# Order of the ScalarE work in the first-tile loop: weight split, activation split and pair-matrix split

A Trainium2 kernel in raw Bass, reviewed for correctness before it was run.

## The reference

~~~python
import numpy as np
import jax
import jax.numpy as jnp
def _softmax(x, axis=-1):
    return jax.nn.softmax(x, axis=axis)
def _gelu(x):
    return jax.nn.gelu(x, approximate=True)
def _silu(x):
    return jax.nn.silu(x)
def _sigmoid(x):
    return jax.nn.sigmoid(x)
def _layernorm(x, axis=-1, eps=1e-05):
    m = jnp.mean(x, axis=axis, keepdims=True)
    v = jnp.var(x, axis=axis, keepdims=True)
    return (x - m) / jnp.sqrt(v + eps)
def _scatter_add(tgt, idx, src, axis=0):
    return tgt.at[idx].add(src)
def _segment_sum(src, seg, n):
    return jax.ops.segment_sum(src, seg, n)
kernel_name = 'mk_rec_standalone_d1_rec_r8_8d88cc'
def setup_inputs(seed: int=0):
    np.random.seed(seed)
    _w = jnp.asarray
    def _rec_inputs():
        import jax
        import jax.numpy as jnp
        _rk = jax.random.key(seed)
        r_x = -0.000125008 + 0.999885 * jax.random.normal(jax.random.fold_in(_rk, 1), (2048, 32, 64), jnp.float32)
        return r_x
    r_x = _rec_inputs()
    def _L0_rec_setup():
        import jax, jax.numpy as jnp
        import numpy as np
        B, N_FEAT, D = (2048, 32, 64)
        HID1, HID2, HOF = (1024, 512, 64)
        OUT = 1
        N_PAIRS = N_FEAT * (N_FEAT - 1) // 2
        EPS = 1e-05
        def _batchnorm(h, g, beta):
            m = jnp.mean(h, axis=0)
            v = jnp.var(h, axis=0)
            return g * (h - m) * jax.lax.rsqrt(v + EPS) + beta
        _IU, _JU = np.triu_indices(N_FEAT, k=1)
        key = jax.random.key(seed)
        ks = jax.random.split(key, 16)
        s = 0.02
        return {'x': jax.random.normal(ks[0], (B, N_FEAT, D), dtype=jnp.float32), 'W1': jax.random.normal(ks[1], (N_FEAT * D, HID1), dtype=jnp.float32) * s, 'b1': jnp.zeros((HID1,), jnp.float32), 'g1': jnp.ones((HID1,), jnp.float32), 'beta1': jnp.zeros((HID1,), jnp.float32), 'W2': jax.random.normal(ks[2], (HID1, HID2), dtype=jnp.float32) * s, 'b2': jnp.zeros((HID2,), jnp.float32), 'g2': jnp.ones((HID2,), jnp.float32), 'beta2': jnp.zeros((HID2,), jnp.float32), 'W3': jax.random.normal(ks[3], (HID2, HOF), dtype=jnp.float32) * s, 'b3': jnp.zeros((HOF,), jnp.float32), 'Wc': jax.random.normal(ks[4], (HOF + N_PAIRS, OUT), dtype=jnp.float32) * s, 'bc': jnp.zeros((OUT,), jnp.float32)}
    _L0_rec_all = _L0_rec_setup()
    _L0_rec_in = {k: v for k, v in _L0_rec_all.items() if k in ('W1', 'b1', 'g1', 'beta1', 'W2', 'b2', 'g2', 'beta2', 'W3', 'b3', 'Wc', 'bc')}
    del _L0_rec_all
    return {'r_x': r_x, 'L0_rec_W1': _L0_rec_in['W1'], 'L0_rec_b1': _L0_rec_in['b1'], 'L0_rec_g1': _L0_rec_in['g1'], 'L0_rec_beta1': _L0_rec_in['beta1'], 'L0_rec_W2': _L0_rec_in['W2'], 'L0_rec_b2': _L0_rec_in['b2'], 'L0_rec_g2': _L0_rec_in['g2'], 'L0_rec_beta2': _L0_rec_in['beta2'], 'L0_rec_W3': _L0_rec_in['W3'], 'L0_rec_b3': _L0_rec_in['b3'], 'L0_rec_Wc': _L0_rec_in['Wc'], 'L0_rec_bc': _L0_rec_in['bc']}
def reference(r_x, L0_rec_W1, L0_rec_b1, L0_rec_g1, L0_rec_beta1, L0_rec_W2, L0_rec_b2, L0_rec_g2, L0_rec_beta2, L0_rec_W3, L0_rec_b3, L0_rec_Wc, L0_rec_bc):
    import jax
    import jax.numpy as jnp
    def _L0_rec_ref(x, W1, b1, g1, beta1, W2, b2, g2, beta2, W3, b3, Wc, bc):
        import jax, jax.numpy as jnp
        import numpy as np
        B, N_FEAT, D = (2048, 32, 64)
        HID1, HID2, HOF = (1024, 512, 64)
        OUT = 1
        N_PAIRS = N_FEAT * (N_FEAT - 1) // 2
        EPS = 1e-05
        def _batchnorm(h, g, beta):
            m = jnp.mean(h, axis=0)
            v = jnp.var(h, axis=0)
            return g * (h - m) * jax.lax.rsqrt(v + EPS) + beta
        _IU, _JU = np.triu_indices(N_FEAT, k=1)
        gram = jnp.einsum('bnd,bmd->bnm', x, x)
        pairs = gram[:, _IU, _JU]
        flat = x.reshape(x.shape[0], -1)
        h = _batchnorm(jax.nn.relu(flat @ W1 + b1), g1, beta1)
        h = _batchnorm(jax.nn.relu(h @ W2 + b2), g2, beta2)
        hof = h @ W3 + b3
        inter = jnp.concatenate([hof, pairs], axis=1)
        return inter @ Wc + bc
    y = _L0_rec_ref(r_x, L0_rec_W1, L0_rec_b1, L0_rec_g1, L0_rec_beta1, L0_rec_W2, L0_rec_b2, L0_rec_g2, L0_rec_beta2, L0_rec_W3, L0_rec_b3, L0_rec_Wc, L0_rec_bc)
    return y
_drawn_inputs = setup_inputs
def setup_inputs(seed=0):
    import zlib
    import numpy as np
    out = dict(_drawn_inputs(seed))
    spreads = {'L0_rec_b1': (0.0, 2.0),
     'L0_rec_g1': (1.0, 0.6),
     'L0_rec_beta1': (0.0, 2.0),
     'L0_rec_b2': (0.0, 2.0),
     'L0_rec_g2': (1.0, 0.6),
     'L0_rec_beta2': (0.0, 0.8),
     'L0_rec_b3': (0.0, 2.0)}
    factors = {'L0_rec_W1': 2.777, 'L0_rec_W2': 2.77, 'L0_rec_W3': 2.716}
    for name, (base, spread) in spreads.items():
        noise = np.random.default_rng([zlib.crc32(name.encode()), seed]).standard_normal(out[name].shape)
        drawn = base * np.exp(spread * noise) if base else spread * noise
        out[name] = jnp.asarray(drawn.astype(out[name].dtype))
    for name, factor in factors.items():
        out[name] = (out[name] * factor).astype(out[name].dtype)
    return out
~~~

## The kernel before

This version deadlocked:

~~~text
DeadlockException: Deadlock detected!
simulate(): machine quiescent with 19 timeline(s) still parked — deadlock:
  core 0 I-1212: parked on SemWait { wait: SyncWait { sync_type: semaphore, id: 116, ant_name: Some("x_hi"), wait_mode: sem_ge_imm, wait_value: Some(1), wait_reg: None }, receive_overhead_ns: 12 }
  core 0 I-225: parked on SemWait { wait: SyncWait { sync_type: semaphore, id: 118, ant_name: Some("w_hi"), wait_mode: sem_ge_imm, wait_value: Some(2), wait_reg: None }, receive_overhead_ns: 35 }
  core 0 I-227: parked on DeviceAcquire { device: Engine { engine: Pool, component: WAIT_STAGE }, role: OTHER, parts: DeviceParts { mask: 65535, mode: 0 } }
  core 0 I-2994: parked on SemWait { wait: SyncWait { sync_type: semaphore, id: 116, ant_name: Some("x_hi"), wait_mode: sem_ge_imm, wait_value: Some(1), wait_reg: None }, receive_overhead_ns: 7 }
  core 0 I-2995: parked on DeviceAcquire { device: Engine { engine: DVE, component: WAIT_STAGE }, role: OTHER, parts: DeviceParts { mask: 65535, mode: 0 } }
  core 0 I-2996: parked on DeviceAcquire { device: Engine { engine: DVE, component: WAIT_STAGE }, role: OTHER, parts: DeviceParts { mask: 65535, mode: 0 } }
  core 0 I-2998: parked on DeviceAcquire { device: Engine { engine: DVE, component: WAIT_STAGE }, role: OTHER, parts: DeviceParts { mask: 65535, mode: 0 } }
  core 0 I-3000: parked on DeviceAcquire { device: Engine { engine: DVE, component: WAIT_STAGE }, role: OTHER, parts: DeviceParts { mask: 65535, mode: 0 } }
[cut]
~~~

~~~python
import concourse.bass as bass
from concourse import mybir
from contextlib import ExitStack
FP32 = mybir.dt.float32
FP32R = mybir.dt.float32r
ALU = mybir.AluOpType
ACT = mybir.ActivationFunctionType
AX = mybir.AxisListType
P = 128
B, NF, D = 2048, 32, 64
F = NF * D
H1, H2, HO = 1024, 512, 64
EPS = 1e-5
NT = 512
TILES = B // NT
KT = F // P
DK = P // NF
HALF = H1 // 2
MT = HALF // P
K2 = H1 // P
M2 = H2 // P
XT_SLOTS = 8
HL_SLOTS = 4
W_STAGE = 4
BLKS = NT // 32
COLS = B // P
LAG = HL_SLOTS
TURNED_EARLY = KT // 2
def build(nc, x, W1, b1, g1, beta1, W2, b2, g2, beta2, W3, b3, Wc, bc, out):
    ctx = ExitStack()
    with ctx:
        def sb(name, shape, dt=FP32):
            return ctx.enter_context(nc.sbuf_tensor(name, shape, dt))
        def sem(name):
            return ctx.enter_context(nc.semaphore(name))
        w_hl = sb("w_hl", [P, KT, 2, HALF], FP32R)
        x_hl = sb("x_hl", [P, HL_SLOTS, 2, NT], FP32R)
        xT = sb("xT", [P, XT_SLOTS, NT])
        x_raw = sb("x_raw", [P, BLKS, NT])
        h1 = sb("h1", [P, K2, TILES, NT])
        w_raw = sb("w_raw", [P, W_STAGE, HALF])
        h2 = x_raw[:, :, :].rearrange("p (m t) (q n j) -> p m (t q) n j", m=M2, n=TILES, j=32)
        pair_sum = h1[:, K2 - 1, :, :].rearrange("p t (q n j) -> p (t q) n j", n=TILES, j=32)
        pair_prod = h1[:, K2 - 2, :, :]
        ident = sb("ident", [P, P])
        ones = sb("ones", [P, P])
        c_raw = sb("c_raw", [P, NF])
        c_mask = sb("c_mask", [P, DK])
        c_full = sb("c_full", [P, NF, DK])
        c_hl = sb("c_hl", [P, 2, P], FP32R)
        NPAR = 3 * K2 + 3 * M2
        par_rows = sb("par_rows", [NPAR, P])
        par = sb("par", [P, NPAR])
        b1_c, g1_c, be1_c = (par[:, i * K2:(i + 1) * K2] for i in range(3))
        b2_c, g2_c, be2_c = (par[:, 3 * K2 + i * M2:3 * K2 + (i + 1) * M2] for i in range(3))
        w3 = sb("w3", [P, M2, HO])
        w3p = sb("w3p", [P, HO])
        wc_b = sb("wc_b", [P, HO])
        b3_b = sb("b3_b", [P, HO])
        bc_b = sb("bc_b", [P, 1])
        w3c = sb("w3c", [P, M2])
        k3 = sb("k3", [P, 1])
        kc = sb("kc", [P, 1])
        st1 = sb("st1", [P, K2, TILES, 6])
        st2 = sb("st2", [P, M2, TILES, 6])
        mv1 = sb("mv1", [P, K2, 2])
        mv2 = sb("mv2", [P, M2, 2])
        ve = sb("ve", [P, K2])
        sd = sb("sd", [P, K2])
        r0 = sb("r0", [P, K2])
        nt = sb("nt", [P, K2])
        a1 = sb("a1", [P, K2])
        c1 = sb("c1", [P, K2])
        b2f = sb("b2f", [P, M2])
        a2 = sb("a2", [P, M2])
        v2 = sb("v2", [P, M2])
        s2 = sb("s2", [P, M2])
        s2s = sb("s2s", [P, 1])
        y_pair = sb("y_pair", [P, COLS])
        y_sb = sb("y_sb", [P, COLS])
        ps = [ctx.enter_context(nc.psum_tensor(f"ps{i}", [P, NT], FP32)) for i in range(8)]
        ps_y, ps_m = ps[6], ps[7]
        ps_par = ps_m[:, 0:NPAR]
        ps_b2 = ps_m[:, 64:64 + M2]
        ps_k = ps_m[:, 96:97]
        x_loaded = sem("x_loaded")
        w_loaded = [sem(f"w_loaded{i}") for i in range(W_STAGE)]
        w2b_loaded = sem("w2b_loaded")
        c_loaded = sem("c_loaded")
        par_loaded = sem("par_loaded")
        l3_loaded = sem("l3_loaded")
        y_stored = sem("y_stored")
        pool_set = sem("pool_set")
        par_turned = sem("par_turned")
        par_ready = sem("par_ready")
        c_split = sem("c_split")
        c_built = sem("c_built")
        turned = sem("turned")
        x_hi = sem("x_hi")
        x_lo = sem("x_lo")
        w_hi = sem("w_hi")
        w_lo = sem("w_lo")
        pe_steps = sem("pe_steps")
        m_done = sem("m_done")
        prod_done = sem("prod_done")
        sum_done = sem("sum_done")
        h1_ready = sem("h1_ready")
        st1_done = sem("st1_done")
        yp_done = sem("yp_done")
        yp_saved = sem("yp_saved")
        ve_ready = sem("ve_ready")
        sd_ready = sem("sd_ready")
        a1_ready = sem("a1_ready")
        w2_hi = sem("w2_hi")
        w2_lo = sem("w2_lo")
        h_hi = sem("h_hi")
        h_lo = sem("h_lo")
        pe_steps2 = sem("pe_steps2")
        b2_done = sem("b2_done")
        b2_ready = sem("b2_ready")
        m2_done = sem("m2_done")
        h2_ready = sem("h2_ready")
        v2_ready = sem("v2_ready")
        s2_ready = sem("s2_ready")
        y_done = sem("y_done")
        y_ready = sem("y_ready")
        dve_chain = sem("dve_chain")
        x_v = x.rearrange("(n j g) i d -> n j g (i d)", n=TILES, j=32)
        w1_v = W1.rearrange("(i t e) n -> t i e n", t=KT, e=DK)
        steps = TILES * KT
        VE = [K2 // 2, K2 // 2, M2 - 1, 1]
        def turned_slot(s, k):
            if s == 0 and k >= XT_SLOTS:
                return h1[:, MT + (k - XT_SLOTS) // TILES, (k - XT_SLOTS) % TILES, :]
            return xT[:, k % XT_SLOTS, :]
        def load_x(eng, n, quarters):
            for q in quarters:
                eng.dma_start(x_raw[32 * q:32 * q + 32, :, :],
                              x_v[n, :, :, q * NT:(q + 1) * NT]).then_inc(x_loaded, 16)
        def reload_x(eng, u, n, quarters):
            eng.wait_ge(turned, u * KT)
            load_x(eng, n, quarters)
        def by_rows(tile):
            return tile.rearrange("p (g j) -> p g j", j=32)
        block = ctx.enter_context(nc.Block())
        @block.sync
        def _(sp):
            def load_w1(s, k):
                if s or k >= W_STAGE:
                    sp.wait_ge(w_hi, s * KT + k - W_STAGE + 1)
                    sp.wait_ge(w_lo, s * KT + k - W_STAGE + 1)
                sp.dma_start(w_raw[:, k % W_STAGE, :],
                             w1_v[k, :, :, s * HALF:(s + 1) * HALF]).then_inc(w_loaded[k % W_STAGE], 16)
            for s in range(2):
                if s == 0:
                    load_x(sp, 0, (0, 1))
                for k in range(KT):
                    load_w1(s, k)
                    if k == TURNED_EARLY + W_STAGE:
                        reload_x(sp, s * TILES + 1, 1, (0, 1))
                with sp.Fori(2, TILES) as n:
                    reload_x(sp, n + s * TILES, n, (0, 1))
                if s == 0:
                    reload_x(sp, TILES, 0, (0, 1))
            for k in range(K2 // 2):
                sp.wait_ge(w_hi, KT + KT - W_STAGE + k + 1)
                sp.wait_ge(w_lo, KT + KT - W_STAGE + k + 1)
                sp.dma_start(w_raw[:, k, :], W2[k * P:(k + 1) * P, :]).then_inc(w_loaded[k], 16)
            sp.wait_ge(x_hi, 2 * steps)
            sp.wait_ge(x_lo, 2 * steps)
            sp.dma_start(xT[:, 0:K2 // 2, :],
                         W2[H1 // 2:H1, :].rearrange("(k p) n -> p k n", p=P)).then_inc(w2b_loaded, 16)
            sp.wait_ge(y_ready, 1)
            sp.dma_start(out.rearrange("(p c) o -> p (c o)", c=COLS), y_sb[:, :]).then_inc(y_stored, 16)
            sp.wait_ge(y_stored, 16)
        @block.gpsimd
        def _(pool):
            pool.memset(c_raw[:, :], 0.0).then_inc(pool_set, 1)
            pool.memset(ident[:, :], 0.0).then_inc(pool_set, 1)
            pool.memset(ones[:, :], 1.0).then_inc(pool_set, 1)
            pool.wait_ge(pool_set, 3)
            pool.affine_select(out=ident[:, :], in_=ident[:, :], compare_op=ALU.not_equal, fill=1.0, base=0,
                               pattern=[[-1, P]], channel_multiplier=1).then_inc(pool_set, 1)
            for s in range(2):
                for k in range(KT):
                    pool.wait_ge(w_loaded[k % W_STAGE], 16 * (s * KT // W_STAGE + k // W_STAGE + 1))
                    pool.wait_ge(w_hi, s * KT + k + 1)
                    if s:
                        pool.wait_ge(pe_steps, steps - KT + k + 1)
                    pool.tensor_tensor(w_hl[:, k, 1, :], w_raw[:, k % W_STAGE, :],
                                       w_hl[:, k, 0, :].bitcast(FP32), ALU.subtract).then_inc(w_lo, 1)
        @block.scalar
        def _(act):
            load_x(act, 0, (2, 3))
            act.wait_ge(pool_set, 1)
            for i in range(NF - 1):
                at = HO + i * (2 * NF - i - 1) // 2
                src = Wc[at:at + NF - 1 - i, :].rearrange("a o -> o a").to_broadcast([DK, NF - 1 - i])
                act.dma_start(c_raw[DK * i:DK * i + DK, i + 1:NF], src).then_inc(c_loaded, 16)
            for i, v in enumerate((b1, g1, beta1)):
                act.dma_start(par_rows[i * K2:(i + 1) * K2, :],
                              v.rearrange("(m p) -> m p", p=P)).then_inc(par_loaded, 16)
            for i, v in enumerate((b2, g2, beta2)):
                act.dma_start(par_rows[3 * K2 + i * M2:3 * K2 + (i + 1) * M2, :],
                              v.rearrange("(m p) -> m p", p=P)).then_inc(par_loaded, 16)
            act.dma_start(w3[:, :, :], W3.rearrange("(m p) h -> p m h", p=P)).then_inc(l3_loaded, 16)
            act.dma_start(wc_b[:, :], Wc[0:HO, :].rearrange("a o -> o a").to_broadcast([P, HO])).then_inc(l3_loaded, 16)
            act.dma_start(b3_b[:, :], b3.rearrange("(o a) -> o a", o=1).to_broadcast([P, HO])).then_inc(l3_loaded, 16)
            act.dma_start(bc_b[:, :], bc.rearrange("(o a) -> o a", o=1).to_broadcast([P, 1])).then_inc(l3_loaded, 16)
            def hi_of_w1(s, k):
                act.wait_ge(w_loaded[k % W_STAGE], 16 * (s * KT // W_STAGE + k // W_STAGE + 1))
                if s:
                    act.wait_ge(pe_steps, steps - KT + k + 1)
                act.copy(w_hl[:, k, 0, :], w_raw[:, k % W_STAGE, :]).then_inc(w_hi, 1)
            def hi_of_x(s, u, k, n_next, first=False):
                act.wait_ge(turned, u * KT + k + 1)
                if not (first and k < HL_SLOTS):
                    act.wait_ge(pe_steps, u * KT + k - HL_SLOTS + 1)
                act.copy(x_hl[:, k % HL_SLOTS, 0, :], turned_slot(s, k)).then_inc(x_hi, 1)
                if k == TURNED_EARLY + 1 and n_next is not None:
                    reload_x(act, u + 1, n_next, (2, 3))
            def relu1(s, u, n):
                for m in range(MT):
                    if m < MT - 1:
                        act.wait_ge(m_done, (u - 1) * (MT - 1) + m + 1)
                    else:
                        act.wait_ge(pe_steps, u * KT)
                    act.activation(h1[:, s * MT + m, n, :], ps[m][:, :], ACT.Relu,
                                   bias=b1_c[:, s * MT + m:s * MT + m + 1]).then_inc(h1_ready, 1)
            def tile1(s, u, n, n_next):
                for k in range(KT):
                    if k == HL_SLOTS - 1:
                        relu1(s, u, n - 1)
                    hi_of_x(s, u, k, n_next)
            for s in range(2):
                for k in range(KT):
                    if s and k == HL_SLOTS - 1:
                        relu1(0, TILES, TILES - 1)
                    hi_of_w1(s, k)
                    if s == 0 and k == 0:
                        act.wait_ge(c_built, 1)
                        act.copy(c_hl[:, 0, :], c_full[:, :, :].rearrange("p j e -> p (j e)")).then_inc(c_split, 1)
                    hi_of_x(s, s * TILES, k, 1, first=(s == 0))
                if s == 0:
                    act.wait_ge(par_ready, 1)
                else:
                    act.wait_ge(yp_saved, 1)
                with act.Fori(1, TILES - 1) as n:
                    tile1(s, n + s * TILES, n, n + 1)
                tile1(s, (s + 1) * TILES - 1, TILES - 1, None if s else 0)
            def root(n):
                act.wait_ge(ve_ready, n + 1)
                act.activation(sd[:, 0:VE[n]], ve[:, 0:VE[n]], ACT.Sqrt).then_inc(sd_ready, 1)
            def hi_of_w2(k):
                act.wait_ge(a1_ready, 1 + k // (K2 // 2))
                if k < K2 // 2:
                    act.wait_ge(w_loaded[k], 16 * (2 * KT // W_STAGE + 1))
                    act.wait_ge(pe_steps, 2 * steps - KT + K2)
                    src = w_raw[:, k, :]
                else:
                    act.wait_ge(w2b_loaded, 16)
                    src = xT[:, k - K2 // 2, :]
                act.activation(w_hl[:, k, 0, :], src, ACT.Copy, scale=a1[:, k:k + 1]).then_inc(w2_hi, 1)
            def hi_of_h1(n, k, first):
                if first:
                    act.wait_ge(pe_steps, 2 * steps - KT + K2 + k + 1)
                    if k >= K2 // 2:
                        act.wait_ge(h1_ready, 2 * TILES * MT)
                else:
                    act.wait_ge(pe_steps2, (n - 1) * K2 + k + 1)
                act.copy(w_hl[:, K2 + k, 0, :], h1[:, k, n, :]).then_inc(h_hi, 1)
            def relu2(n):
                for m in range(M2):
                    if m < M2 - 1:
                        act.wait_ge(m2_done, n * (M2 - 1) + m + 1)
                    else:
                        act.wait_ge(pe_steps2, (n + 1) * K2)
                    act.activation(h2[:, m, :, n, :], by_rows(ps[m][:, :]), ACT.Relu, bias=b2f[:, m:m + 1]).then_inc(h2_ready, 1)
            root(0)
            for k in range(K2 // 2):
                hi_of_w2(k)
            for k in range(K2 // 2):
                hi_of_h1(0, k, True)
            relu1(1, 2 * TILES, TILES - 1)
            for k in range(K2 // 2, K2):
                hi_of_h1(0, k, True)
            root(1)
            for k in range(K2 // 2, K2):
                hi_of_w2(k)
            act.wait_ge(b2_ready, 1)
            with act.Fori(1, TILES) as n:
                for k in range(K2):
                    if k == K2 - 1:
                        relu2(n - 1)
                    hi_of_h1(n, k, False)
            for m in range(M2):
                act.wait_ge(m2_done, (TILES - 1) * (M2 - 1) + m + 1)
                act.activation(h2[:, m, :, TILES - 1, :], by_rows(ps[m][:, :]), ACT.Relu, bias=b2f[:, m:m + 1]).then_inc(h2_ready, 1)
                if m >= M2 - 2:
                    root(m - M2 + 4)
        @block.tensor
        def _(pe):
            pe.wait_ge(pool_set, 4)
            pe.wait_ge(par_loaded, 96)
            pe.transpose(ps_par, par_rows[:, :], ident[0:NPAR, 0:NPAR]).then_inc(par_turned, 1)
            def three(acc, w_hi_ap, w_lo_ap, x_hi_ap, x_lo_ap, start, stop):
                pe.matmul(acc, w_hi_ap, x_hi_ap, start=start, stop=False)
                pe.matmul(acc, w_hi_ap, x_lo_ap, start=False, stop=False)
                return pe.matmul(acc, w_lo_ap, x_hi_ap, start=False, stop=stop)
            def step1(s, u, k, first_in_sweep):
                hi, lo = x_hl[:, k % HL_SLOTS, 0, :], x_hl[:, k % HL_SLOTS, 1, :]
                pe.wait_ge(x_hi, u * KT + k + 1)
                pe.wait_ge(x_lo, u * KT + k + 1)
                if first_in_sweep:
                    pe.wait_ge(w_hi, s * KT + k + 1)
                    pe.wait_ge(w_lo, s * KT + k + 1)
                for m in range(MT):
                    if k == 0 and not (s == 0 and first_in_sweep):
                        pe.wait_ge(h1_ready, (u - 1) * MT + m + 1)
                    cols = slice(m * P, (m + 1) * P)
                    mm = three(ps[m][:, :], w_hl[:, k, 0, cols], w_hl[:, k, 1, cols], hi, lo, k == 0, k == KT - 1)
                    if k == KT - 1 and m < MT - 1:
                        mm.then_inc(m_done, 1)
                if s == 0:
                    if first_in_sweep and k == 0:
                        pe.wait_ge(c_split, 2)
                    if not (first_in_sweep and k < 2):
                        pe.wait_ge(prod_done, u * KT + k - 1)
                    mm = three(ps[4 + k % 2][:, :], c_hl[:, 0, :], c_hl[:, 1, :], hi, lo, True, True)
                mm.then_inc(pe_steps, 1)
            for s in range(2):
                for k in range(KT):
                    step1(s, s * TILES, k, True)
                    if s and k == 7:
                        pe.wait_ge(sum_done, TILES * (KT - 1))
                        for c in range(COLS):
                            mm = pe.matmul(ps_y[:, c:c + 1], pair_sum[:, c, :, :].rearrange("p n j -> p (n j)"),
                                           ones[:, 0:1], start=True, stop=True)
                        mm.then_inc(yp_done, 1)
                with pe.Fori(1, TILES) as n:
                    for k in range(KT):
                        step1(s, n + s * TILES, k, False)
            def step2(n, k, first, m_from=0, m_to=M2):
                pe.wait_ge(h_hi, n * K2 + k + 1)
                pe.wait_ge(h_lo, n * K2 + k + 1)
                if first:
                    pe.wait_ge(w2_hi, k + 1)
                    pe.wait_ge(w2_lo, k + 1)
                for m in range(m_from, m_to):
                    if k == 0:
                        if first:
                            pe.wait_ge(h1_ready, (2 * TILES - 1) * MT + m + 1)
                        else:
                            pe.wait_ge(h2_ready, (n - 1) * M2 + m + 1)
                    cols = slice(m * P, (m + 1) * P)
                    mm = three(ps[m][:, :], w_hl[:, k, 0, cols], w_hl[:, k, 1, cols],
                               w_hl[:, K2 + k, 0, :], w_hl[:, K2 + k, 1, :], k == 0, k == K2 - 1)
                    if k == K2 - 1 and (m < M2 - 1 or m_from):
                        mm.then_inc(m2_done, 1)
                    elif m == M2 - 1 and not m_from:
                        mm.then_inc(pe_steps2, 1)
            for k in range(K2):
                step2(0, k, True)
                if k == K2 // 2:
                    pe.wait_ge(a1_ready, 2)
                    for m in range(M2):
                        for kk in range(K2):
                            w = w_raw[:, kk, m * P:(m + 1) * P] if kk < K2 // 2 else \
                                xT[:, kk - K2 // 2, m * P:(m + 1) * P]
                            mm = pe.matmul(ps_b2[:, m:m + 1], w, c1[:, kk:kk + 1], start=(kk == 0), stop=(kk == K2 - 1))
                    mm.then_inc(b2_done, 1)
            with pe.Fori(1, TILES - 1) as n:
                for k in range(K2):
                    step2(n, k, False)
            for m in range(M2):
                for k in range(K2):
                    step2(TILES - 1, k, False, m, m + 1)
            pe.wait_ge(yp_saved, 1)
            for m in range(M2):
                pe.wait_ge(v2_ready, 1 if m < M2 - 1 else 2)
                for c in range(COLS):
                    mm = pe.matmul(ps_y[:, c:c + 1], h2[:, m, c, :, :].rearrange("p n j -> p (n j)"), v2[:, m:m + 1],
                                   start=(m == 0 and c == 0), stop=(m == M2 - 1), skip_group_check=True)
            mm.then_inc(y_done, 1)
            pe.wait_ge(s2_ready, 1)
            pe.matmul(ps_k, ones[:, :], s2s[:, :], start=True, stop=True).then_inc(y_done, 1)
        @block.vector
        def _(dve):
            chain = [0]
            def link(ins):
                chain[0] += 1
                ins.then_inc(dve_chain, 1)
                dve.wait_ge(dve_chain, chain[0])
            def build_c():
                dve.wait_ge(pool_set, 4)
                link(dve.tensor_reduce(c_mask[:, :], ident[:, :].rearrange("p (i e) -> p e i", e=DK), AX.X, ALU.max))
                dve.wait_ge(c_loaded, 16 * (NF - 1))
                for e in range(DK):
                    last = dve.tensor_scalar(c_full[:, :, e], c_raw[:, :], c_mask[:, e:e + 1], None, ALU.mult)
                last.then_inc(c_built, 1)
                dve.wait_ge(c_split, 1)
                dve.tensor_tensor(c_hl[:, 1, :], c_full[:, :, :].rearrange("p j e -> p (j e)"),
                                  c_hl[:, 0, :].bitcast(FP32), ALU.subtract).then_inc(c_split, 1)
            def turn(s, u, k):
                if k == 0:
                    dve.wait_ge(x_loaded, (u + 1) * 64)
                dve.transpose(turned_slot(s, k),
                              x_raw[:, :, :].rearrange("p b (i d) -> p b i d", d=D)[:, :, :, DK * k:DK * k + DK]
                              ).then_inc(turned, 1)
            def lo_of_x(s, u, k, first=False):
                dve.wait_ge(x_hi, u * KT + k + 1)
                if not (first and k < HL_SLOTS):
                    dve.wait_ge(pe_steps, u * KT + k - HL_SLOTS + 1)
                dve.tensor_tensor(x_hl[:, k % HL_SLOTS, 1, :], turned_slot(s, k),
                                  x_hl[:, k % HL_SLOTS, 0, :].bitcast(FP32), ALU.subtract).then_inc(x_lo, 1)
            def product(n, k):
                dve.wait_ge(pe_steps, n * KT + k + 1)
                dst = pair_sum[:, :, n, :] if k == 0 else by_rows(pair_prod[:, k % 4, :])
                dve.tensor_tensor(dst, by_rows(ps[4 + k % 2][:, :]), by_rows(turned_slot(0, k)),
                                  ALU.mult).then_inc(prod_done, 1)
            def add_up(n, k):
                dve.wait_ge(prod_done, n * KT + k + 1)
                if k >= 2:
                    dve.wait_ge(sum_done, n * (KT - 1) + k - 1)
                dve.tensor_tensor(pair_sum[:, :, n, :], pair_sum[:, :, n, :], by_rows(pair_prod[:, k % 4, :]),
                                  ALU.add).then_inc(sum_done, 1)
            def stats1(s, u, n, m):
                dve.wait_ge(h1_ready, (u - 1) * MT + m + 1)
                dve.bn_stats(st1[:, s * MT + m, n, :], h1[:, s * MT + m, n, :]).then_inc(st1_done, 1)
            def steps_of(s, u, n, first=False, last=False):
                for k in range(KT):
                    if k < LAG and (s == 0 and not first or s == 1 and first):
                        product(n - 1, KT + k - LAG)
                    elif k >= LAG and s == 0:
                        product(n, k - LAG)
                    lo_of_x(s, u, k, first and s == 0)
                    for kk in (2 * k + 1, 2 * k + 2):
                        if kk < KT:
                            turn(s, u, kk)
                    if k == KT - 1 and not last:
                        turn(s, u + 1, 0)
                    if k <= LAG and (s == 0 and not first or s == 1 and first):
                        add_up(n - 1, KT + k - LAG - 1)
                    elif k >= LAG + 2 and s == 0:
                        add_up(n, k - LAG - 1)
                    if HL_SLOTS <= k < HL_SLOTS + MT:
                        if not first:
                            stats1(s, u, n - 1, k - HL_SLOTS)
                        elif s:
                            stats1(s - 1, u, TILES - 1, k - HL_SLOTS)
                    if first and s == 0 and k == 0:
                        build_c()
            def fold_scale(g, be, mv, a, c, lo, hi, batch):
                w = hi - lo
                dve.tensor_scalar(ve[:, 0:w], mv[:, lo:hi, 1], EPS, None, ALU.add).then_inc(ve_ready, 1)
                dve.wait_ge(sd_ready, batch + 1)
                link(dve.reciprocal(r0[:, 0:w], sd[:, 0:w]))
                link(dve.tensor_tensor(nt[:, 0:w], r0[:, 0:w], r0[:, 0:w], ALU.mult))
                link(dve.tensor_tensor(nt[:, 0:w], nt[:, 0:w], ve[:, 0:w], ALU.mult))
                link(dve.tensor_scalar(nt[:, 0:w], nt[:, 0:w], -0.5, 1.5, ALU.mult, ALU.add))
                link(dve.tensor_tensor(nt[:, 0:w], nt[:, 0:w], r0[:, 0:w], ALU.mult))
                link(dve.tensor_tensor(a[:, lo:hi], nt[:, 0:w], g[:, lo:hi], ALU.mult))
                link(dve.tensor_tensor(nt[:, 0:w], mv[:, lo:hi, 0], a[:, lo:hi], ALU.mult))
                return dve.tensor_tensor(c[:, lo:hi], be[:, lo:hi], nt[:, 0:w], ALU.subtract)
            def lo_of_w2(k):
                dve.wait_ge(w2_hi, k + 1)
                src = w_raw[:, k, :] if k < K2 // 2 else xT[:, k - K2 // 2, :]
                dve.scalar_tensor_tensor(w_hl[:, k, 1, :], src, a1[:, k:k + 1], w_hl[:, k, 0, :].bitcast(FP32),
                                         ALU.mult, ALU.subtract).then_inc(w2_lo, 1)
            def lo_of_h1(n, k):
                dve.wait_ge(h_hi, n * K2 + k + 1)
                dve.tensor_tensor(w_hl[:, K2 + k, 1, :], h1[:, k, n, :], w_hl[:, K2 + k, 0, :].bitcast(FP32),
                                  ALU.subtract).then_inc(h_lo, 1)
            for s in range(2):
                if s == 0:
                    turn(0, 0, 0)
                steps_of(s, s * TILES, s * TILES, first=True)
                if s == 0:
                    dve.wait_ge(par_turned, 1)
                    dve.tensor_copy(par[:, :], ps_par).then_inc(par_ready, 1)
                    dve.wait_ge(l3_loaded, 64)
                    for m in range(M2):
                        link(dve.tensor_tensor(w3p[:, :], w3[:, m, :], wc_b[:, :], ALU.mult))
                        link(dve.tensor_reduce(w3c[:, m:m + 1], w3p[:, :], AX.X, ALU.add))
                    link(dve.tensor_tensor(w3p[:, :], b3_b[:, :], wc_b[:, :], ALU.mult))
                    link(dve.tensor_reduce(k3[:, :], w3p[:, :], AX.X, ALU.add))
                    link(dve.tensor_tensor(k3[:, :], k3[:, :], bc_b[:, :], ALU.add))
                else:
                    dve.wait_ge(yp_done, 1)
                    dve.tensor_copy(y_pair[:, :], ps_y[:, 0:COLS]).then_inc(yp_saved, 1)
                with dve.Fori(1, TILES - s) as n:
                    steps_of(s, n + s * TILES, n)
            steps_of(1, 2 * TILES - 1, TILES - 1, last=True)
            dve.wait_ge(st1_done, TILES * MT)
            for m in range(MT):
                link(dve.bn_aggr(mv1[:, m, :], st1[:, m, :, :].rearrange("p t s -> p (t s)")))
            fold_scale(g1_c, be1_c, mv1, a1, c1, 0, MT, 0).then_inc(a1_ready, 1)
            for k in range(K2 // 2):
                lo_of_w2(k)
            for k in range(K2 // 2):
                lo_of_h1(0, k)
            for m in range(MT):
                stats1(1, 2 * TILES, TILES - 1, m)
            dve.wait_ge(st1_done, 2 * TILES * MT)
            for m in range(MT, K2):
                link(dve.bn_aggr(mv1[:, m, :], st1[:, m, :, :].rearrange("p t s -> p (t s)")))
            fold_scale(g1_c, be1_c, mv1, a1, c1, MT, K2, 1).then_inc(a1_ready, 1)
            for k in range(K2 // 2, K2):
                lo_of_w2(k)
                lo_of_h1(0, k)
            dve.wait_ge(b2_done, 1)
            dve.tensor_tensor(b2f[:, :], ps_b2, b2_c, ALU.add).then_inc(b2_ready, 1)
            def stats2(n, m):
                dve.wait_ge(h2_ready, n * M2 + m + 1)
                return dve.bn_stats(st2[:, m, n, :], h2[:, m, :, n, :])
            with dve.Fori(1, TILES) as n:
                for k in range(K2 - 1):
                    lo_of_h1(n, k)
                for m in range(M2):
                    stats2(n - 1, m)
                lo_of_h1(n, K2 - 1)
            def norm2(lo, hi, batch):
                for m in range(lo, hi):
                    link(stats2(TILES - 1, m))
                    link(dve.bn_aggr(mv2[:, m, :], st2[:, m, :, :].rearrange("p t s -> p (t s)")))
                link(fold_scale(g2_c, be2_c, mv2, a2, s2, lo, hi, batch))
                dve.tensor_tensor(v2[:, lo:hi], a2[:, lo:hi], w3c[:, lo:hi], ALU.mult).then_inc(v2_ready, 1)
                link(dve.tensor_tensor(s2[:, lo:hi], s2[:, lo:hi], w3c[:, lo:hi], ALU.mult))
            norm2(0, M2 - 1, 2)
            norm2(M2 - 1, M2, 3)
            dve.tensor_reduce(s2s[:, :], s2[:, :], AX.X, ALU.add).then_inc(s2_ready, 1)
            dve.wait_ge(y_done, 2)
            link(dve.tensor_tensor(kc[:, :], k3[:, :], ps_k, ALU.add))
            dve.scalar_tensor_tensor(y_sb[:, :], ps_y[:, 0:COLS], kc[:, 0:1], y_pair[:, :], ALU.add,
                                     ALU.add).then_inc(y_ready, 1)
_INS = ['r_x', 'L0_rec_W1', 'L0_rec_b1', 'L0_rec_g1', 'L0_rec_beta1', 'L0_rec_W2', 'L0_rec_b2', 'L0_rec_g2',
        'L0_rec_beta2', 'L0_rec_W3', 'L0_rec_b3', 'L0_rec_Wc', 'L0_rec_bc']
_OUTS = [((B, 1), 'float32')]
def kernel(**inputs):
    import numpy as _np
    import concourse.bacc as _bacc
    from concourse import mybir as _mybir
    from concourse.bass_utils import run_bass_kernel_spmd as _run
    nc = _bacc.Bacc("TRN2", target_bir_lowering=False, num_devices=1)
    arrays, args = {}, []
    for name in _INS:
        a = _np.ascontiguousarray(inputs[name])
        arrays[f"in_{name}_dram"] = a
        args.append(nc.dram_tensor(f"in_{name}_dram", a.shape, _mybir.dt.from_np(a.dtype), kind="ExternalInput").ap())
    for i, (shape, dtype) in enumerate(_OUTS):
        dt = _mybir.dt.from_np(_np.dtype(dtype))
        args.append(nc.dram_tensor(f"out_{i}_dram", shape, dt, kind="ExternalOutput").ap())
    build(nc, *args)
    r = _run(nc, [arrays], core_ids=[0])
    got = tuple(r.results[0][f"out_{i}_dram"] for i in range(len(_OUTS)))
    return got[0]
~~~

## The change

The kernel computes a two-layer batch-normalised MLP plus a weighted pairwise-interaction term, using hi/lo float32r splits and hand-placed semaphores. The version before stopped at once because ScalarE waited for the pair matrix before it produced the first high half of x. This version issues `hi_of_x` for step 0 first and only then waits on `c_built` and copies the high half of the pair matrix. VectorE can then finish its own step 0 and reach `build_c`.

~~~diff
--- before.py
+++ after.py
@@ -236,12 +236,12 @@
                 for k in range(KT):
                     if s and k == HL_SLOTS - 1:
                         relu1(0, TILES, TILES - 1)
                     hi_of_w1(s, k)
+                    hi_of_x(s, s * TILES, k, 1, first=(s == 0))
                     if s == 0 and k == 0:
                         act.wait_ge(c_built, 1)
                         act.copy(c_hl[:, 0, :], c_full[:, :, :].rearrange("p j e -> p (j e)")).then_inc(c_split, 1)
-                    hi_of_x(s, s * TILES, k, 1, first=(s == 0))
                 if s == 0:
                     act.wait_ge(par_ready, 1)
                 else:
                     act.wait_ge(yp_saved, 1)
~~~

## The check

The check is the build for the chip, then a run in the instruction-level simulator with its race detector on. The run must end, and the outputs must be finite and agree with the reference within bounds. The ways it can end:

A. it passes
B. a data race: two accesses to the same memory (SBUF, PSUM or DRAM) that nothing orders, a PSUM bank conflict among them
C. a semaphore race: a wait that different increments can meet, or an increment or clear that is not ordered with a wait and can change what the wait sees
D. deadlock or hang: instructions wait on each other for ever, whether the build finds the cycle, the simulator stops, or the run times out
E. NaN or inf turns up in an output or on the way
F. wrong values: finite, but they differ from the reference by more than the check allows
G. a read of memory that was never written or still holds another tile's data, or an access out of bounds
H. the build refuses the kernel: no space, an operand or instruction that the hardware rules do not allow, or a check of the builder such as low-precision accumulation
I. the chip stops the program with an error

## The review, before the run

Constants: TILES=4, KT=16, MT=4, K2=8, M2=4, HL_SLOTS=4, XT_SLOTS=8, LAG=4.

**Start-up cycle (least trusted).** ScalarE now runs `hi_of_w1(0,0)`, `hi_of_x(0,0,0)`, then `act.wait_ge(c_built, 1)`. VectorE's `lo_of_x` needs `x_hi`>=1, which is now met. It turns slices 1 and 2 and enters `build_c`, which needs `pool_set` 4 and `c_loaded` 16*31=496; those 31 DMAs are issued earlier on ScalarE. `c_built` frees ScalarE, `c_split` 1 frees VectorE, and `c_split` 2 frees TensorE. Pool's wait for `w_hi` 2 is met by the next ScalarE step. No cycle remains.

**Steady state, sweep 0.** TensorE step k waits `prod_done` u*16+k-1, which is the product of step k-2. VectorE issues that product at its step k+2. Its step k+1 needs `pe_steps` >= u*16+k-2, already met when TensorE stands at step k. Across tiles, TensorE step 15 waits for product 13, issued at step 1 of the next tile. That needs `x_loaded` (u+2)*64, and the reload needs only `turned` (u+1)*16, reached at VectorE step 7. The SP reload after `load_w1(12)` needs the same.

**PSUM.** Banks 0-3 are read after `m_done` or `pe_steps` u*16 and rewritten after `h1_ready` (u-1)*4+m+1. Banks 4-5 alternate under `prod_done`. Bank 6 is guarded by `yp_done` and `yp_saved`. Bank 7 is guarded by `par_turned`, `b2_done` and `y_done`. The last group in `ps_y` sets start only for m=0, c=0. As the Trainium skill's PSUM page says, a first matmul clears the written bits of the whole bank, so the other columns overwrite at m=0 and accumulate later.

**Reused SBUF.**
- `x_hl`: both halves wait `pe_steps` u*16+k-3. TensorE had waited `x_lo`, so VectorE's read of the high half is also finished.
- `xT` in sweep 1 has eight slots. At step k the furthest turn is 2k+2, whose old occupant is 2k-6 <= k for k<=6. At k=7 only slice 15 is turned, replacing 7. `x_hi` has been waited for each.
- `h1[4..7]` holds turned slices, products and sums. The first `relu1(1,5,0)` comes after `yp_saved`, which follows `sum_done` 60=4*15. Adds per tile are 1..10 in the tile and 11..15 in the next, so 15.
- `x_raw` reloads wait `turned` u*16. `h2` reuses it after all turns.
- `w_raw` loads wait on both `w_hi` and `w_lo`. The W2 rows are the ninth load per slot, matching 16*9.
- `w_hl[0..7]` is rewritten after `pe_steps` 120, and `w_hl[8+k]` after 121+k.

**Layer two counts.** `pe_steps2` reaches 24, the largest value waited for. `m2_done` gets 3+3+3+4=13, and the last ReLU waits 10..13. `st1_done` has reached 16 when the first fold asks for 16, then 32. `root(2)` needs `ve_ready` 3, which depends only on m=0..2. `b2_ready` is waited after all eight `hi_of_w2`, so TensorE can reach `b2_done`.

**Semaphore uniqueness.** `w_loaded` has one semaphore per slot. `x_loaded`, `c_loaded`, `par_loaded` (96) and `l3_loaded` (64) are waited only at full totals, and later x loads are ordered behind `turned`. The two `c_split` increments, from ScalarE then VectorE, are ordered.

**Same-engine reads.** VectorE chains use `link`, `prod_done`, `sum_done` or `st1_done`. Earlier `st2` entries are covered by the linked last `bn_stats` on an in-order engine. ScalarE waits `h1_ready` 32 before reading the late `h1`.

**Layout and numerics.** Partition 4*i+e matches W1 rows i*64+4k+e. Column g*32+j and the row regrouping give batch p*16+c, matching the output view. The Wc offset i*(63-i)/2 is right. The batchnorm folding and the Newton step on rsqrt are right. The split drops only lo*lo. Every column that is read has been written. Shapes and space are unchanged from a version that built, at about 207 of 208 KiB.

Chances: A 87%, B 3%, C 2%, D 3%, E 1%, F 2%, G 1%, H 0.5%, I 0.5%.

Forecast: A.

## The result

The version failed with a data race.

~~~text
RaceCondition: Single-core race (core 0)
WRITE(xT) without proper synchronization with prior op READ(xT) which is DVE instruction #295, but this WRITE is only synchronized with DVE instructions through #294.
Prior Instruction I-3504 : DVE TensorTensor wait:S[pe_steps]>=65 out=[dt.float32r@x_hl_set+512:[[4096, 128], [1, 512]]] in=[dt.float32@xT_set+2048:[[4096, 128], [1, 512]], dt.float32@x_hl_set:[[4096, 128], [1, 512]]] op=AluOpType.subtract  update:S[x_lo]++1
Current Instruction I-3516 : DVE StreamTranspose out=[dt.float32@xT_set+2048:[[4096, 128], [1, 512]]] in=[dt.float32@x_raw_set+48:[[8192, 128], [64, 128], [1, 4]]]  update:S[turned]++1
~~~

## The repair

A later version passed the same check. Against the failing version:

~~~diff
--- before.py
+++ after.py
@@ -401,7 +401,13 @@
                 dve.wait_ge(c_split, 1)
                 dve.tensor_tensor(c_hl[:, 1, :], c_full[:, :, :].rearrange("p j e -> p (j e)"),
                                   c_hl[:, 0, :].bitcast(FP32), ALU.subtract).then_inc(c_split, 1)
-            def turn(s, u, k):
+            def turn(s, u, k, first=False, after_a=False):
+                if s == 1 and k >= XT_SLOTS:
+                    dve.wait_ge(x_lo, u * KT + k - XT_SLOTS + 1)
+                elif not first:
+                    dve.wait_ge(x_lo, (u - 1) * KT + (k + XT_SLOTS if s == 1 and not after_a else k) + 1)
+                    if s == 0 or after_a:
+                        dve.wait_ge(prod_done, (u - 1) * KT + k + 1)
                 if k == 0:
                     dve.wait_ge(x_loaded, (u + 1) * 64)
                 dve.transpose(turned_slot(s, k),
@@ -436,7 +442,7 @@
                     lo_of_x(s, u, k, first and s == 0)
                     for kk in (2 * k + 1, 2 * k + 2):
                         if kk < KT:
-                            turn(s, u, kk)
+                            turn(s, u, kk, first and s == 0, first and s == 1)
                     if k == KT - 1 and not last:
                         turn(s, u + 1, 0)
                     if k <= LAG and (s == 0 and not first or s == 1 and first):
@@ -473,7 +479,7 @@
                                   ALU.subtract).then_inc(h_lo, 1)
             for s in range(2):
                 if s == 0:
-                    turn(0, 0, 0)
+                    turn(0, 0, 0, first=True)
                 steps_of(s, s * TILES, s * TILES, first=True)
                 if s == 0:
                     dve.wait_ge(par_turned, 1)
~~~

## Which parts matter

Each of these was run through the same check:

- only the part of the repair at lines 404 to 404 (from `def turn(s, u, k):`) of the failing version: was refused by the build ("ValueError: I-2993: sem-ge-imm wait on semaphore #117 (x_lo) compares with -15, which the hardware reads as unsigned 4294967281. A wait value must be between 0 and 2147483647. /   line 560, in kernel: r = _run(nc, [arrays], core_ids=[0])")
- the repair without its part at lines 439 to 439 (from `turn(s, u, kk)`) of the failing version: was refused by the build ("ValueError: I-2996: sem-ge-imm wait on semaphore #117 (x_lo) compares with -14, which the hardware reads as unsigned 4294967282. A wait value must be between 0 and 2147483647. /   line 560, in kernel: r = _run(nc, [arrays], core_ids=[0])")
- the repair without its part at lines 476 to 476 (from `turn(0, 0, 0)`) of the failing version: was refused by the build ("ValueError: I-2993: sem-ge-imm wait on semaphore #117 (x_lo) compares with -15, which the hardware reads as unsigned 4294967281. A wait value must be between 0 and 2147483647. /   line 560, in kernel: r = _run(nc, [arrays], core_ids=[0])")

## Why

The race lies in lines that the change did not touch. `turn` writes an `xT` slot with no wait for VectorE's own earlier read of that slot in `lo_of_x`. The version before stopped near its start, so moving `hi_of_x` only let the run get this far.

**The pair, from the message.**
- The prior read waits `pe_steps>=65`. In `lo_of_x` that value is `u * KT + k - HL_SLOTS + 1`, so u*16+k = 68: u=4, k=4, the first tile of sweep 1. Its input `xT_set+2048` is slot 4 of 512 elements.
- The current write reads `x_raw_set+48`. The offset is `DK * k`, so k=12, and 12 % 8 is slot 4 again. This is `turn(1, 4, 12)`, issued at step 5.

**VectorE order, steps 3 to 5.**
- Step 3 ends with `add_up(3, 14)`.
- Step 4 is `lo_of_x` 4, turns 9 and 10, `add_up(3, 15)` and one `stats1`.
- Step 5 starts with `lo_of_x` 5, then turns 11 and 12.

**What turn 12 knows to be finished.**
- `lo_of_x` 5 waits `pe_steps` 66. TensorE reaches that after its step 1 of this tile, so it covers `x_lo` only up to slice 1.
- The same instruction waits `x_hi` 70. ScalarE raises that after `turned` 70, which is turn 5, issued at step 2.
- `add_up(3, 15)` waits `sum_done` 3*15+14 = 59, which is the increment of `add_up(3, 14)`. That is the VectorE instruction directly in front of `lo_of_x` 4.

So the knowledge ends one instruction short of the read, which matches "through #294" against #295. Turns 8 to 11 replace slices 0 to 3. At turn 8 the sum chain has proved `add_up(3, 12)`, at turns 9 and 10 `add_up(3, 13)`, and at turn 11 `add_up(3, 14)`; each stands behind the read in question, so the chain happens to cover them. Turn 12 is the first one it does not cover. Turns 13 to 15 have no better cover by the same count. Turn 15 stands directly behind `lo_of_x` 7, which reads the slot it overwrites. Later tiles of sweep 1 have no `add_up` at all.

**The repair.** The line that answers this pair is `dve.wait_ge(x_lo, u * KT + k - XT_SLOTS + 1)` under `if s == 1 and k >= XT_SLOTS:`. For turn 12 it asks 64+12-8+1 = 69, exactly the increment of `lo_of_x` for u=4, k=4. That instruction stands earlier in the VectorE code, so the wait cannot block on itself. It is a real order, not a silencing of the check.

The `elif` branch waits for the occupant left by the previous tile, and for its product where sweep 0 used it. By count, existing waits already cover slices below 8 in the later tiles of sweep 1. There, `lo_of_x` at step 0 has waited for `pe_steps` u*16-3, which covers slice 12, while turns 1 and 2 replace slices 9 and 10. No run shows whether the repair needs this branch.

The partial runs decide only that the `first` flag is needed for the build. At `turn(0, 0, 0)` the `elif` wait is (0-1)*16+0+1 = -15, and at `turn(0, 0, 1)` it is -14, the two refused values. `first` keeps the very first tile out of that branch. `after_a` selects the occupant left by sweep 0.

A smaller repair would be only the `if s == 1 and k >= XT_SLOTS:` wait (not run). The evidence also does not settle which further pairs the detector would have named after this first one.

## On a chip

Nothing shown settles harm for this write-after-read on one engine. The Trainium skill's PSUM page calls that engine's queue strictly first-in first-out, and its VectorE page, for consecutive VectorE instructions without a semaphore, reports stale data for reads after writes, a hazard that one intervening operation removes; six VectorE instructions stand between the reported pair. The directly adjacent pair, `lo_of_x` 7 and turn 15, has less margin, but no page measures that case.

## The review in hindsight

The step that went wrong is the `xT` line: "At step k the furthest turn is 2k+2, whose old occupant is 2k-6 <= k for k<=6", closed with "`x_hi` has been waited for each." The inequality shows only that the read stands earlier in VectorE's code. The `x_hi` increment of a slice shows that ScalarE has finished its read; it does not prove VectorE's own read of that slice in `lo_of_x`, whose completion is signalled by `x_lo`. That issue order on one engine is enough was assumed.

The code itself warned against this. `link`, and the `prod_done` and `sum_done` waits in `add_up`, order VectorE against VectorE, while `turn` carries only the `x_loaded` wait, and only for k == 0. Asking which wait lets VectorE know that `x_lo` reached 69 before turn 12 finds none: `pe_steps` 66 proves slice 1, and `sum_done` 59 proves the instruction before the read. The k=7 case, where turn 15 directly follows the read of slot 7, was written down in the review and passed over.

The paragraph "Same-engine reads" treated reads after writes only and never took up writes after reads. The account of the start-up cycle was right: the run did get past it.

## What to carry to other kernels

In raw code with hand-placed semaphores, check a reused buffer against every reader, including readers on the writer's own engine: between two VectorE instructions the race detector wants a wait or an explicit drain that proves the read finished, not merely program order. For each overwrite, compute the semaphore value that each engine's last reader raises and find the wait that reaches it. Cover that comes from an unrelated chain can run out part-way through a tile, so count every slice and every phase. After a deadlock is repaired, review everything that the stopped run never reached.
